# A change to a kernel

A Trainium2 kernel in raw Bass. Each change is traced through the code before it is run; then its result is given, and at the end why.

## The inputs

The reference program's inputs, by name, type and shape:

~~~text
x: float32 [4, 512, 128]
ctx_1024: float32 [4, 32, 128]
mask_Bx1xSxS2_ik1: int32 [4, 1, 512, 32]
g_xattn: float32 [4]
g_ffn: float32 [4]
L0_xattn_Wq: float32 [128, 128]
L0_xattn_bq: float32 [128]
L0_xattn_Wk: float32 [128, 128]
L0_xattn_bk: float32 [128]
L0_xattn_Wv: float32 [128, 128]
L0_xattn_bv: float32 [128]
L0_xattn_Wo: float32 [128, 128]
L0_xattn_bo: float32 [128]
L0_ffn_ln_scale: float32 [128]
L0_ffn_ln_bias: float32 [128]
L0_ffn_gate_w: float32 [8, 128]
L0_ffn_Wg: float32 [8, 128, 256]
L0_ffn_Wu: float32 [8, 128, 256]
L0_ffn_Wd: float32 [8, 256, 128]
L0_ffn_sWg: float32 [128, 256]
L0_ffn_sWu: float32 [128, 256]
L0_ffn_sWd: float32 [256, 128]
L1_xattn_ln1_g: float32 [128]
L1_xattn_ln1_b: float32 [128]
L1_xattn_ln2_g: float32 [128]
L1_xattn_ln2_b: float32 [128]
L1_xattn_Wq: float32 [128, 128]
L1_xattn_Wk: float32 [128, 128]
L1_xattn_Wv: float32 [128, 128]
L1_xattn_Wfc: float32 [128, 128]
L1_ffn_router_w: float32 [128, 8]
L1_ffn_w1: float32 [8, 128, 512]
L1_ffn_w2: float32 [8, 512, 128]
L1_ffn_bias: float32 [1, 1, 128]
L2_xattn_Wv: float32 [8, 8]
L2_xattn_Wk: float32 [8, 8]
L2_xattn_Wq: float32 [8, 8]
L2_xattn_Wout: float32 [128, 128]
L2_xattn_bout: float32 [128]
L2_ffn_router_w: float32 [8, 128]
L2_ffn_expert_bias: float32 [8]
L2_ffn_w1: float32 [8, 256, 128]
L2_ffn_w3: float32 [8, 256, 128]
L2_ffn_w2: float32 [8, 128, 256]
L2_ffn_sw1: float32 [2, 256, 128]
L2_ffn_sw3: float32 [2, 256, 128]
L2_ffn_sw2: float32 [2, 128, 256]
L3_xattn_Wq: float32 [128, 128]
L3_xattn_bq: float32 [128]
L3_xattn_Wv: float32 [128, 128]
L3_xattn_bv: float32 [128]
L3_ffn_Wr: float32 [128, 8]
L3_ffn_W1: float32 [8, 128, 512]
L3_ffn_b1: float32 [8, 512]
L3_ffn_W2: float32 [8, 512, 128]
L3_ffn_b2: float32 [8, 128]
~~~

## The kernel

This version passes the check below. Parts that the changes do not touch are left out, as marked.

~~~python
import concourse.bass as bass
from concourse import mybir
from contextlib import ExitStack
F32 = mybir.dt.float32
BF16 = mybir.dt.bfloat16
I32 = mybir.dt.int32
U32 = mybir.dt.uint32
ALU = mybir.AluOpType
ACT = mybir.ActivationFunctionType
AX = mybir.AxisListType
P = 128
B, S, D, KEYS = 4, 512, 128, 32
TOK = B * S
NTILE = TOK // P
NG = B
GT = S // P
HEADS, HD = 16, 8
HC = P // KEYS
NC = HEADS // HC
VW = HC * HD + HC
E = 8
EPS = 1e-5
LAYERS = 4
# ... lines 24 to 38 left out
def flamingo(nc, x_d, ctx_d, mask_d, cols_d, rows_d, attnw_d, small_d, w1_d, w2_d, b1_d, b2_d, out_d):
    ctx = ExitStack()
    with ctx:
# ... lines 42 to 46 left out
        ctx_sb = sb("ctx_sb", [P, D])
        ctxn = sb("ctxn", [P, D])
        ctxT = sb("ctxT", [P, P])
        ctxTn = sb("ctxTn", [P, P])
        ctxR = sb("ctxR", [P, 2, B, HC, KEYS])
        cols = sb("cols", [P, 10 + 4 * E])
        rows = sb("rows", [P, 5 * P + 8 + 8])
        attnw = sb("attnw", [P, 11, P])
        small = sb("small", [P, 3, HD])
        blockw = sb("blockw", [P, 3, P])
# ... lines 57 to 66 left out
        kblk = sb("kblk", [P, B, HEADS, KEYS])
        vblk = sb("vblk", [P, B, NC, VW])
        v3 = sb("v3", [KEYS, B, D])
# ... lines 70 to 72 left out
        prob = sb("prob", [P, 2, HEADS, KEYS])
        probT = sb("probT", [P, 2, NC, P])
# ... lines 75 to 78 left out
        stat = sb("stat", [P, 2 * GT, 6])
        mv = sb("mv", [P, 2 * GT, 2])
        rstd = sb("rstd", [P, 2 * GT])
# ... lines 82 to 85 left out
        router0 = sb("router0", [P, E])
        router0_b = sb("router0_b", [P, E])
        mx = sb("mx", [P, 2, HEADS])
        rinv = sb("rinv", [P, 2, HEADS])
        maskT = sb("maskT", [KEYS, TOK], BF16)
        every = sb("every", [KEYS, HEADS, KEYS], BF16)
        xfT = sb("xfT", [P, TOK])
        mask_i = xfT[0:KEYS, :].bitcast(I32)
# ... lines 94 to 101 left out
        place = sb("place", [P, GT, 2, E])
# ... lines 103 to 129 left out
        lgs = place[:, :, 0, :]
        ysb = xn2
        row = sb("row", [P, TURN], U32)
        ident = sb("ident", [P, P])
        headmask = sb("headmask", [P, HEADS])
        chunkmask = sb("chunkmask", [P, HC])
        before = sb("before", [P, P], BF16)
        onesb = sb("onesb", [P, P], BF16)
        ones = sb("ones", [1, P])
# ... lines 139 to 149 left out
        bank = [ctx.enter_context(nc.psum_tensor(f"bank{i}", [P, 512], F32)) for i in range(8)]
        slots = nc.dram_tensor("slots", [E * REGION, ROW], F32, kind="Internal").ap()
        slots1 = nc.dram_tensor("slots1", [SEG * CAP, ROW], F32, kind="Internal").ap()
        result = nc.dram_tensor("result", [2 * TOK, D], F32, kind="Internal").ap()
        C = {n: cols[:, i:i + 1] for i, n in enumerate(
            ["bq0", "bk0", "ln1_g", "ln1_b", "ln2_g", "ln2_b", "ffn_g", "ffn_b", "bq3", "bv3"])}
        router = [cols[:, 10 + E * l:10 + E * (l + 1)] for l in range(LAYERS)]
        R = {n: i * P for i, n in enumerate(["bv0", "bo0", "bo2", "bv3", "ffn1"])}
        ebias = rows[:, 5 * P:5 * P + E]
        gates = rows[:, 5 * P + E:5 * P + E + 8]
        WQ = [attnw[:, 0, :], attnw[:, 4, :], blockw[:, 0, :], attnw[:, 9, :]]
        WK = [attnw[:, 1, :], attnw[:, 5, :], blockw[:, 1, :], attnw[:, 10, :]]
        WV = [attnw[:, 2, :], attnw[:, 6, :], blockw[:, 2, :], attnw[:, 10, :]]
        WO = [attnw[:, 3, :], attnw[:, 7, :], attnw[:, 8, :], None]
        SCALE = [HD ** -0.5, HD ** -0.5, D ** -0.5, 1.0]
        ld_ctx = sem("ld_ctx")
        ld_x = sem("ld_x")
        ld_more_x = sem("ld_more_x")
        ld_small = sem("ld_small")
        ld_attn = sem("ld_attn")
        ld_mask = sem("ld_mask")
        ld_heads = sem("ld_heads")
# ... lines 172 to 174 left out
        blk_done = sem("blk_done")
        tg_done = sem("tg_done")
        names = [
            "c_stat", "c_root", "c_norm", "c_t", "c_T", "c_k", "c_kT", "c_v", "c_blk",
# ... lines 179 to 187 left out
        Z = {n: sem(n) for n in names}
# ... lines 189 to 201 left out
            return 16 * sum(len(range(q, TILES[i], n)) for i in range(l))
        def g_at(l, g):
            return l * NG + g
# ... lines 205 to 219 stand in the diff
        FIRST_PART = [20, 0, 24, 0]
        AHEAD = [4, 0, 2, 0]
        LATE_AT = [[], [], [-12] * 4 + [-11] * 3 + [-6] * 2 + [-5], []]
# ... lines 223 to 235 left out
        def last_step(l):
            return int(max(AT[l]["place"], AT[l]["scatter"] + 3) + 0.5) + PERIOD[l] * (NG - 1)
        def walk(l, tile, pieces, part=None):
            for s in range(int(min(AT[l].values())) - 1, last_step(l) + 1):
# ... lines 240 to 246 left out
                if part is not None and l and NSH[l - 1]:
                    for at, (g, i) in zip(LATE_AT[l - 1], late_parts(l - 1)):
                        if at == s:
# ... lines 250 to 265 left out
        def steps(tiles, step, engine=None):
# ... lines 267 to 270 left out
                step(s, e)
                e.pop(s - 2, None)
        block = ctx.enter_context(nc.Block())
# ... lines 274 to 283 stand in the diff
            sp.dma_start(attnw[:, 4:], attnw_d[:, 4:]).then_inc(ld_attn, 16)
            sp.dma_start(w1[0][:], w1_d[0]).then_inc(ld_w[0], 16)
            sp.dma_start(w2[0][:, 0:(E + 1) * 2], w2_d[0]).then_inc(ld_w[0], 16)
            sp.wait_ge(const, 1)
            sp.dma_start(slots1.rearrange("(t p) d -> p t d", p=P),
                         zeros[:].unsqueeze(1).to_broadcast([P, SEG * CAP // P, ROW])).then_inc(zero_done, 16)
            for h in range(HEADS):
                sp.dma_start(small[h * HD:(h + 1) * HD], small_d).then_inc(ld_heads, 16)
            for l in (1, 2):
                sp.dma_start(w1[l][:], w1_d[l]).then_inc(ld_w[l], 16)
                sp.dma_start(w2[l][:], w2_d[l]).then_inc(ld_w[l], 16)
            for l in range(LAYERS):
                src = slots1 if l == 1 else slots
                if l != 1:
                    npad = sum(1 for i in range(l + 1) if i != 1)
                    sp.wait_ge(Z["m_pad"], npad)
                    for r in numbers(mybir.EngineType.SP, pad_r, 0, E, E * REGION - P):
                        sp.dma_start(slots[bass.ds(r, P), :], zeros[:]).then_inc(padded, 16)
                    sp.wait_ge(padded, 16 * E * npad)
                else:
                    sp.wait_ge(zero_done, 16)
                sp.wait_ge(scat[l], 16 * TOPK[l] * NTILE)
                sp.wait_ge(Z["m_tab"], l + 1)
                base = tile_base(l)
                def load(s, r):
                    q = s % RING
                    if s >= RING:
                        sp.wait_ge(Z["t_x"], s + (base - RING + 1))
                        sp.wait_ge(Z["t_id"], s + (base - RING + 1))
                    sp.dma_start(xg[:, q, :], src[bass.ds(r, P), :]).then_inc(filled[q], 16)
# ... lines 314 to 318 left out
                for s in range(0, n, RING):
                    for i, r in enumerate(starts(s, min(RING, n - s))):
                        load(s + i, r)
                for q in range(RING):
                    sp.wait_ge(put[q], ring_base(l + 1, q))
                for g in range(NG):
                    for k in range(TOPK[l]):
                        r0 = k * TOK + g * S
                        sp.dma_start(pay[:, k, g * GT:(g + 1) * GT, 0:D],
                                     result[r0:r0 + S, :].rearrange("(t p) d -> p t d", p=P)).then_inc(back[g], 16)
                if l == 0:
                    sp.dma_start(w1[3][:, 0:E], w1_d[3]).then_inc(ld_w[3], 16)
                    sp.wait_ge(Z["s_y"], NG)
                    sp.dma_start(w2[3][:, 0:4 * E], w2_d[3]).then_inc(ld_w[3], 16)
                if l == 1:
                    sp.dma_start(b1[:], b1_d).then_inc(ld_w[3], 16)
                    sp.dma_start(b2, b2_d.to_broadcast([P, E * D])).then_inc(ld_w[3], 16)
            for g in range(NG):
                sp.wait_ge(Z["x_done"], g + 1)
                sp.dma_start(out_d[g * S:(g + 1) * S, :].rearrange("(t p) d -> p t d", p=P),
                             x[:, g * GT:(g + 1) * GT]).then_inc(out_done, 16)
            sp.wait_ge(out_done, 16 * NG)
        @block.gpsimd
        def _(pool):
            pool.memset(zeros[:], 0.0).then_inc(const, 1)
            pool.memset(ident[:], 0.0)
            pool.memset(headmask[:], 1.0)
# ... lines 346 to 348 left out
            pool.memset(ones[:], 1.0)
# ... lines 350 to 364 left out
            pool.affine_select(out=ident[:], in_=ident[:], compare_op=ALU.not_equal, fill=1.0, base=0,
# ... lines 366 to 370 left out
            pool.affine_select(out=every[:], in_=every[:], compare_op=ALU.not_equal, fill=1.0, base=0,
                               pattern=[[0, HEADS], [-1, KEYS]], channel_multiplier=1)
            pool.affine_select(out=headmask[:], in_=headmask[:], compare_op=ALU.is_ge, fill=0.0, base=0,
                               pattern=[[-HD, HEADS]], channel_multiplier=1)
            pool.affine_select(out=chunkmask[:], in_=chunkmask[:], compare_op=ALU.is_ge, fill=0.0, base=0,
                               pattern=[[-KEYS, HC]], channel_multiplier=1)
            pool.drain()
            pool.affine_select(out=headmask[:], in_=headmask[:], compare_op=ALU.is_ge, fill=0.0, base=HD - 1,
                               pattern=[[HD, HEADS]], channel_multiplier=-1)
            pool.affine_select(out=chunkmask[:], in_=chunkmask[:], compare_op=ALU.is_ge, fill=0.0, base=KEYS - 1,
                               pattern=[[KEYS, HC]], channel_multiplier=-1)
# ... lines 382 to 388 left out
            def roots(lo, hi, done, twice=False):
                pool.tensor_scalar(shift[:, lo:hi], mv[:, lo:hi, 0], -1.0, None, ALU.mult)
                if twice:
                    own(pool.tensor_scalar(rstd[:, lo:hi], mv[:, lo:hi, 1], 1 + EPS, EPS * EPS, ALU.mult, ALU.add))
                else:
                    own(pool.tensor_scalar(rstd[:, lo:hi], mv[:, lo:hi, 1], EPS, None, ALU.add))
                own(pool.tensor_tensor(rstd[:, lo:hi], rstd[:, lo:hi], minus_half[:, lo:hi], ALU.pow))
                pool.tensor_tensor(shift[:, lo:hi], shift[:, lo:hi], rstd[:, lo:hi],
# ... lines 397 to 402 left out
            def root_routed(l, g):
# ... lines 404 to 407 left out
                if l == 0:
                    if g:
                        pool.wait_ge(Z["r_pick"], g)
                    pool.tensor_scalar(spread0[:], mv[:, GT:, 1], EPS, None, ALU.add)
                    own(pool.tensor_scalar(rstd_twice[:], mv[:, GT:, 1], 1 + EPS, EPS * EPS, ALU.mult, ALU.add))
                    own(pool.tensor_tensor(rstd_twice[:], rstd_twice[:], minus_half[:, 0:GT], ALU.pow))
                    own(pool.tensor_tensor(again[:], spread0[:], rstd[:, GT:], ALU.mult))
                    pool.tensor_tensor(again[:], again[:], rstd_twice[:], ALU.mult).then_inc(Z["r_again"], 1)
            def scatter_rows(k, half):
                def scatter(l, g):
# ... lines 418 to 430 left out
                return scatter
            def context(l, g):
                pool.wait_ge(Z["c_stat"], 1)
                roots(GT, GT + 1, Z["c_root"])
            for l in range(LAYERS):
# ... lines 436 to 442 stand in the diff
                base = tile_base(l)
                for s in range(TILES[l]):
                    pool.wait_ge(Z["t_ysb"], s + (base + 1))
# ... lines 446 to 450 left out
                        bounds_check=2 * TOK - 1, oob_is_err=False).then_inc(put[s % RING], 16)
        @block.tensor
        def _(pe):
# ... lines 454 to 469 stand in the diff
                pe.matmul(out[:, 0:P], WK[l], src[:], start=True, stop=True).then_inc(Z["c_k"], 1)
# ... lines 471 to 490 stand in the diff
                        pe.matmul(bank[0][:].rearrange("p (t n) -> p t n", t=GT), onesb[:],
                                  onesb[:].unsqueeze(1).to_broadcast([P, GT, P]), start=True, stop=True)
                pe.wait_ge(Z["a_sc"], g_at(l, g) + 1)
                for t in range(GT):
                    last = pe.transpose(bank[0][:, t * P:(t + 1) * P], xn[:, t, :], ident[:])
                last.then_inc(Z["a_xt"], 1)
            def queries(l, g):
                pe.wait_ge(Z["a_xT"], g_at(l, g) + 1)
                if l == g == 0:
                    pe.wait_ge(ld_small, 16 * 3)
                pe.matmul(bank[0][:], WQ[l], xT[:], start=True, stop=True).then_inc(Z["a_q"], 1)
            def tile(l, s):
                if l == 3:
                    return
                if 0 <= s - 1 < NTILE:
                    n, N = s - 1, n_at(l, s - 1)
                    pe.wait_ge(Z["a_exp"], N + 1)
                    if N >= 1:
                        pe.wait_ge(Z["a_pT"], N)
                    pt = prob[:, n % 2].rearrange("p (c j) k -> p c (j k)", c=NC)
                    for c in range(NC):
                        last = pe.transpose(bank[4][:, c * P:(c + 1) * P], pt[:, c, :], ident[:])
                    last.then_inc(Z["a_pt"], 1)
                if 0 <= s - 3 < NTILE:
                    n, N = s - 3, n_at(l, s - 3)
                    pe.wait_ge(Z["a_oT"], N + 1)
                    if N >= 1:
                        pe.wait_ge(Z["a_x"], N)
                    if l != 1:
                        if n == 0:
                            pe.wait_ge(Z["bo_rows"], 1 + l // 2)
                        pe.matmul(bank[7][:, 0:P], onesb[:], bo_rows[:, l // 2, :], start=True, stop=False)
                    pe.matmul(bank[7][:, 0:P], oT[:, n % 2, :], WO[l], start=l == 1, stop=True).then_inc(Z["a_pr"], 1)
# ... lines 524 to 531 stand in the diff
                        pe.wait_ge(Z["s_x"], NG)
                    out = bank[2 + n % 2][:]
                    last = pe.matmul(out, qT[:, g % 2, n % GT * P:(n % GT + 1) * P],
# ... lines 535 to 539 left out
                if 0 <= s - 1 < NTILE:
                    n, N = s - 1, n_at(l, s - 1)
                    pe.wait_ge(Z["a_pT"], N + 1)
                    if N >= 1:
                        pe.wait_ge(Z["a_o"], N)
                    for c in range(NC):
# ... lines 546 to 548 left out
                if 0 <= s - 2 < NTILE:
                    n, N = s - 2, n_at(l, s - 2)
                    pe.wait_ge(Z["a_o"], N + 1)
                    if N >= 1:
                        pe.wait_ge(Z["a_oT"], N)
                    pe.transpose(bank[5][:, 0:P], o[:, n % 2, :], ident[:]).then_inc(Z["a_ot"], 1)
            def scores3(l, g):
# ... lines 556 to 561 stand in the diff
                                     kT[:, g * KEYS:(g + 1) * KEYS], start=True, stop=True)
                last.then_inc(Z["a_s"], 1)
            def transpose3(l, g):
                pe.wait_ge(Z["a_o"], n_at(3, g) + 1)
                pe.wait_ge(Z["a_pT"], n_at(3, g))
                for t in range(GT):
                    last = pe.transpose(bank[4][0:KEYS, t * P:(t + 1) * P], prob[:, 0, t, :], ident[:])
                last.then_inc(Z["a_pt"], 1)
            def values3(l, g):
                pe.wait_ge(Z["a_pT"], n_at(3, g) + 1)
                pe.wait_ge(Z["a_x"], n_at(3, g))
                for t in range(GT):
                    last = pe.matmul(bank[6][:, t * P:(t + 1) * P], probT[0:KEYS, 0, t, :], v3[:, g, :],
                                     start=True, stop=True)
# ... lines 576 to 581 stand in the diff
                    pe.wait_ge(Z["r_xT"], g_at(l, g))
                for t in range(GT):
                    last = pe.transpose(bank[1][:, t * P:(t + 1) * P], pay[:, 0, g * GT + t, 0:D], ident[:])
                last.then_inc(Z["r_xt"], 1)
            def logits(l, g):
# ... lines 587 to 589 left out
                src = xfT[:, g * S:(g + 1) * S]
                w = router[l] if l else router0[:]
                for t in range(GT):
                    last = pe.matmul(bank[BANK_R[l][1]][:, t * E:(t + 1) * E], src[:, t * P:(t + 1) * P], w,
                                     start=True, stop=True)
                last.then_inc(Z["r_lg"], 1)
            def ranks(l, g):
# ... lines 597 to 600 left out
                def add(out, w, counts, n, start=False, stop=False):
                    if l == 1:
                        return pe.matmul(out, w[:], counts.to_broadcast([P, n, 2, E]), start=start, stop=stop)
                    for k in range(TOPK[l]):
                        last = pe.matmul(out, w[:], counts[:, :, k:k + 1, :].to_broadcast([P, n, 2, E]),
                                         start=start and k == 0, stop=stop and k == TOPK[l] - 1)
                    return last
                pe.matmul(out, onesb[:], row_base[l == 1][:].unsqueeze(1).to_broadcast([P, GT, 2, E]), start=True, stop=False)
# ... lines 609 to 627 left out
            def shared(l, g, i):
                n = 2 * (NG * grown(NSH, l) + NSH[l] * g) + i
                if i < 2 * NSH[l]:
# ... lines 631 to 637 stand in the diff
                              start=True, stop=True)
                    pe.matmul(bank[4 + c][:], w1[l][:, E + j, (2 + c) * P:(3 + c) * P], xfT[:, g * S:(g + 1) * S],
                              start=True, stop=True).then_inc(Z["s_h"], 1)
# ... lines 641 to 654 left out
            def experts(l):
# ... lines 656 to 660 left out
                def transpose_x(k):
                    q = k % RING
                    pe.wait_ge(filled[q], 16 * (k // RING + 1) + ring_base(l, q))
                    pe.transpose(bank[k % 2][:, 0:P], xg[:, q, 0:D], ident[:]).then_inc(Z["t_x"], 1)
                def first(k, e):
# ... lines 666 to 670 left out
                    for c in range(WIDE // P):
                        last = pe.matmul(bank[2 + p][:, c * P:(c + 1) * P], weights[:, c * P:(c + 1) * P], xgT[:, p, :],
                                         start=True, stop=True)
# ... lines 674 to 681 stand in the diff
                        last = pe.matmul(bank[6 + k % 2][:, 0:D], hid[:, k % 2, c * P:(c + 1) * P],
                                         w2f[:, bass.ds(e * (nf * D) + c * D, D)], start=c == 0, stop=c == nf - 1)
                    last.then_inc(Z["t_y"], 1)
# ... lines 685 to 690 left out
                    if 0 <= k - 2 < n:
                        second(k - 2, e[k - 2])
                steps(n, step, (mybir.EngineType.PE, l))
# ... lines 694 to 702 stand in the diff
                    (at["tokens_r"], GROUPS, transpose_routed),
                    (at["logits"], GROUPS, logits),
                    (at["ranks"], GROUPS, ranks)], shared)
# ... lines 706 to 710 left out
        def _(act):
            act.wait_ge(const, 1)
            def preload(function):
# ... lines 714 to 742 stand in the diff
                                          scale=rstd[:, lo + t:lo + t + 1])
                last.then_inc(done, 1)
            def scale_tokens(l, g):
# ... lines 746 to 748 left out
                scale(lambda t: xn[:, t, :], lambda t: x[:, g * GT + t, :], 0, Z["a_sc"])
            def scale_routed(l, g):
                act.wait_ge(Z["r_root"], g_at(l, g) + 1)
                scale(lambda t: pay[:, 0, g * GT + t, 0:D], lambda t: x[:, g * GT + t, :], GT, Z["r_sc"])
            def copy_tokens(l, g):
# ... lines 754 to 756 left out
                if l == 1:
                    act.activation(xT[:], bank[0][:], ACT.Identity, bias=C["ln2_b"], scale=C["ln2_g"]).then_inc(Z["a_xT"], 1)
                else:
                    act.copy(xT[:], bank[0][:]).then_inc(Z["a_xT"], 1)
            def copy_queries(l, g):
                act.wait_ge(Z["a_q"], g_at(l, g) + 1)
                if l in (0, 3):
                    act.activation(qT[:, g % 2], bank[0][:], ACT.Identity,
                                   bias=C["bq0" if l == 0 else "bq3"]).then_inc(Z["a_qT"], 1)
                else:
                    act.copy(qT[:, g % 2], bank[0][:]).then_inc(Z["a_qT"], 1)
            def tile(l, s):
                if l == 3:
                    return
                if 0 <= s - 1 < NTILE:
                    n, N = s - 1, n_at(l, s - 1)
                    act.wait_ge(Z["a_pt"], N + 1)
                    if N >= 2:
                        act.wait_ge(Z["a_pv"], N - 1)
                    act.copy(probT[:, n % 2].rearrange("p c n -> p (c n)"), bank[4][:]).then_inc(Z["a_pT"], 1)
                if 0 <= s < NTILE:
                    act.wait_ge(Z["a_sub"], n_at(l, s) + 1)
                    act.activation(prob[:, s % 2], prob[:, s % 2], ACT.Exp, scale=SCALE[l]).then_inc(Z["a_exp"], 1)
                if 0 <= s - 2 < NTILE:
                    n, N = s - 2, n_at(l, s - 2)
                    act.wait_ge(Z["a_ot"], N + 1)
                    if N >= 2:
                        act.wait_ge(Z["a_pr"], N - 1)
                    act.copy(oT[:, n % 2, :], bank[5][:, 0:P]).then_inc(Z["a_oT"], 1)
            def exp3(l, g):
                act.wait_ge(Z["a_sub"], n_at(3, g) + 1)
                act.activation(prob[:, 0, 0:GT, :], prob[:, 0, 0:GT, :], ACT.Exp).then_inc(Z["a_exp"], 1)
            def copy3(l, g):
                act.wait_ge(Z["a_pt"], n_at(3, g) + 1)
                act.wait_ge(Z["a_pr"], n_at(3, g))
                act.copy(probT[0:KEYS, 0].rearrange("p t n -> p (t n)"), bank[4][0:KEYS, :]).then_inc(Z["a_pT"], 1)
            def copy_routed(l, g):
                act.wait_ge(Z["r_xt"], g_at(l, g) + 1)
                act.copy(xfT[:, g * S:(g + 1) * S], bank[1][:]).then_inc(Z["r_xT"], 1)
                if TOPK[l] == 2:
                    act.wait_ge(Z["r_sc"], g_at(l, g) + 1)
                    act.copy(pay[:, 1, g * GT:(g + 1) * GT, 0:D],
                             pay[:, 0, g * GT:(g + 1) * GT, 0:D]).then_inc(Z["r_rows"], 1)
            def exp_logits(l):
                act.wait_ge(Z["r_top"], l + 1)
                act.activation(ex[:], ex[:], ACT.Exp).then_inc(Z["r_ex"], 1)
            def shared(l, g, i):
# ... lines 804 to 809 left out
                elif l == 2 and (g, i) == late_parts(l)[-1]:
                    preload(ACT.Exp)
            def experts(l):
                base = tile_base(l)
                nf = FC[l]
                def copy_x(k):
                    act.wait_ge(Z["t_x"], k + (base + 1))
                    act.copy(xgT[:, k % 2, :], bank[k % 2][:, 0:P]).then_inc(Z["t_xT"], 1)
                def function(k, e):
# ... lines 819 to 828 left out
                    for c in range(nf):
                        last = act.activation(hid[:, p, c * P:(c + 1) * P], bank[2 + p][:, c * P:(c + 1) * P], ACT.Gelu,
                                              bias=b1[:, bass.ds(e * nf + c, 1)])
# ... lines 832 to 836 left out
                    if 0 <= k - 1 < n:
                        function(k - 1, e.get(k - 1))
                steps(n, step, (mybir.EngineType.Activation, l) if l == 3 else None)
# ... lines 840 to 848 stand in the diff
                    (0, three, exp3), (2, three, copy3),
                    (at["scale_r"], GROUPS, scale_routed),
                    (at["tokens_r"], GROUPS, copy_routed)], shared)
                exp_logits(l)
                if l in (1, 3):
                    preload(ACT.Gelu_apprx_tanh if l == 1 else ACT.Gelu)
# ... lines 855 to 859 left out
                if l < 2:
                    preload(ACT.Exp)
        @block.vector
        def _(dve):
            dve.wait_ge(const, 2)
            def statistics(g, lo, done):
                dve.drain()
                for t in range(GT):
                    dve.bn_stats(stat[:, lo + t, :], x[:, g * GT + t, :])
                dve.drain()
                for t in range(GT):
                    last = dve.bn_aggr(mv[:, lo + t, :], stat[:, lo + t, :])
                last.then_inc(done, 1)
            def stats(l, g):
                if g_at(l, g):
                    dve.wait_ge(Z["a_root"], g_at(l, g))
                if l == 0 and g < 2:
                    dve.wait_ge((ld_x, ld_more_x)[g], 16)
# ... lines 878 to 886 left out
            def prepare(l, g):
# ... lines 888 to 891 left out
            def bias_rows(i, name):
                dve.drain()
                dve.tensor_scalar(bo_left[:, 0], rows[:, R[name]:R[name] + P], 1.0 / KEYS, None, ALU.mult)
                dve.drain()
                for c in range(HC - 1):
                    dve.tensor_copy(bo_parts[:, c], bo_left[:, c])
                    dve.drain()
                    if c + 1 < HC - 1:
                        dve.tensor_tensor(bo_left[:, c + 1], bo_left[:, c], bo_parts[:, c], ALU.subtract)
                    if c == 0:
                        last = dve.tensor_scalar(bo_rows[:, i], bo_parts[:, 0], chunkmask[:, 0:1], None, ALU.mult)
                    else:
                        last = dve.scalar_tensor_tensor(bo_rows[:, i], bo_parts[:, c], chunkmask[:, c:c + 1], bo_rows[:, i],
                                                        ALU.mult, ALU.add)
# ... lines 906 to 933 stand in the diff
                        dve.tensor_copy(router0_b[:], bank[5][:, 3 * P:3 * P + E])
                    for b in range(B):
                        dve.tensor_tensor(kblk[:, b],
                                          kT[:, b * KEYS:(b + 1) * KEYS].unsqueeze(1).to_broadcast([P, HEADS, KEYS]),
                                          headmask[:].unsqueeze(2).to_broadcast([P, HEADS, KEYS]), ALU.mult)
                    dve.wait_ge(Z["c_v"], l + 1)
# ... lines 940 to 954 stand in the diff
                if 0 <= s - 4 < NTILE:
                    dve.wait_ge(Z["a_pr"], n_at(l, s - 4) + 1)
                    dve.scalar_tensor_tensor(x[:, s - 4, :], bank[7][:, 0:P], tg[:, l:l + 1], x[:, s - 4, :],
                                             ALU.mult, ALU.add).then_inc(Z["a_x"], 1)
                soft, norm = 0 <= s < NTILE, 0 <= s - 2 < NTILE
                if norm:
                    p, M = (s - 2) % 2, n_at(l, s - 2)
                    dve.wait_ge(Z["a_pv"], M + 1)
                    pv = bank[6][:, 0:NC * VW].rearrange("p (c w) -> p c w", c=NC)
                    dve.reciprocal(rinv[:, p, :].rearrange("p (c j) -> p c j", c=NC), pv[:, :, HC * HD:VW])
                if soft:
                    N = n_at(l, s)
                    dve.wait_ge(Z["a_s"], N + 1)
                    sc = bank[2 + s % 2][:].rearrange("p (h k) -> p h k", h=HEADS)
# ... lines 969 to 971 left out
                if norm:
                    if M >= 2:
                        dve.wait_ge(Z["a_ot"], M - 1)
                    dve.tensor_tensor(o[:, p, :].rearrange("p (c j d) -> p c j d", c=NC, j=HC),
                                      pv[:, :, 0:HC * HD].rearrange("p c (j d) -> p c j d", j=HC),
                                      rinv[:, p, :].rearrange("p (c j) -> p c j", c=NC).unsqueeze(3)
                                      .to_broadcast([P, NC, HC, HD]), ALU.mult).then_inc(Z["a_o"], 1)
                if soft:
                    if N >= 2:
                        dve.wait_ge(Z["a_pt"], N - 1)
                    dve.tensor_tensor(prob[:, s % 2], sc, mx[:, s % 2, :].unsqueeze(2).to_broadcast([P, HEADS, KEYS]),
                                      ALU.subtract).then_inc(Z["a_sub"], 1)
            def soft3(l, g):
                dve.wait_ge(Z["a_s"], n_at(3, g) + 1)
                dve.wait_ge(Z["a_pt"], n_at(3, g))
                sc = bank[2][:, 0:GT * KEYS].rearrange("p (t k) -> p t k", t=GT)
                dve.tensor_reduce(mx[:, 0, 0:GT], sc, AX.X, ALU.max)
                dve.drain()
                dve.tensor_tensor(prob[:, 0, 0:GT, :], sc, mx[:, 0, 0:GT].unsqueeze(2).to_broadcast([P, GT, KEYS]),
                                  ALU.subtract).then_inc(Z["a_sub"], 1)
            def norm3(l, g):
# ... lines 993 to 997 left out
                dve.tensor_tensor(prob[:, 0, 0:GT, :], prob[:, 0, 0:GT, :],
                                  rinv[:, 1, 0:GT].unsqueeze(2).to_broadcast([P, GT, KEYS]),
# ... lines 1000 to 1004 left out
            def pick(l, g):
# ... lines 1006 to 1011 left out
                if l == 2:
                    dve.tensor_tensor(lgs, lg, ebias.unsqueeze(1).to_broadcast([P, GT, E]), ALU.add)
# ... lines 1014 to 1022 left out
                dve.tensor_tensor(picks[:, g], iota_e[:].unsqueeze(1).unsqueeze(1).to_broadcast([P, GT, 2, E]),
                                  topi[:, :, 0:2].unsqueeze(3).to_broadcast([P, GT, 2, E]),
                                  ALU.is_equal).then_inc(Z["r_pick"], 1)
            def place_rows(l, g):
                dve.wait_ge(Z["r_rank"], g_at(l, g) + 1)
                rk = bank[BANK_R[l][2]][:, 0:GT * SEG].rearrange("p (t k e) -> p t k e", t=GT, k=2)
                if l == 1:
                    dve.tensor_tensor(place[:], rk, limit[:].unsqueeze(1).to_broadcast([P, GT, 2, E]), ALU.is_ge)
                    dve.drain()
                    dve.scalar_tensor_tensor(place[:], place[:], float(NOWHERE), rk, ALU.mult, ALU.add)
                    dve.drain()
                    rk = place[:]
                dve.tensor_tensor(place[:], rk, picks[:, g], ALU.mult)
                with nc.allow_low_precision(reason="counts up to 4, and whole numbers below 2 ** 24"):
# ... lines 1037 to 1039 left out
                    dve.tensor_reduce(pos[:, g * GT:(g + 1) * GT, :], place[:], AX.X, ALU.add).then_inc(Z["r_pos"], 1)
            def weights(l):
# ... lines 1042 to 1051 left out
                dve.tensor_tensor(wts[:], ex[:, :, 0:2], over[:].unsqueeze(2).to_broadcast([P, NTILE, 2]), ALU.mult)
                dve.drain()
                if l == 0:
# ... lines 1055 to 1060 left out
                    dve.tensor_tensor(wts[:], wts[:], over[:].unsqueeze(2).to_broadcast([P, NTILE, 2]), ALU.mult)
# ... lines 1062 to 1066 left out
            def tables(l):
                dve.tensor_tensor(ex[:], top[:], top[:, :, 0:1].to_broadcast([P, NTILE, 8]),
                                  ALU.subtract).then_inc(Z["r_top"], 1)
                if l == 1:
# ... lines 1071 to 1073 left out
                    dve.tensor_tensor(valid[:, 0:n].rearrange("p (e k j) -> p e k j", e=E, k=2),
                                      count[:].rearrange("p (k e) -> p e k", k=2).unsqueeze(3).to_broadcast([P, E, 2, CAP // P]),
# ... lines 1076 to 1086 left out
                dve.tensor_tensor(cmp1[:], cnt.unsqueeze(2).to_broadcast([P, E, NTILE]),
                                  slot128[:].unsqueeze(1).to_broadcast([P, E, NTILE]), ALU.is_gt)
# ... lines 1089 to 1092 left out
                dve.tensor_tensor(cmp2[:], upper[:], ntil[:].unsqueeze(1).to_broadcast([P, E, E]), ALU.mult)
# ... lines 1094 to 1096 left out
                dve.tensor_tensor(cumx[:], cum[:], ntil[:], ALU.subtract)
# ... lines 1098 to 1104 left out
                dve.tensor_tensor(ge_ex[:], ge_ex[:], ge_in[:], ALU.subtract)
                dve.tensor_scalar(te[:], te[:], float(E - 1), None, ALU.min)
                dve.drain()
                dve.tensor_tensor(tb[:], part[:], tb[:], ALU.subtract)
# ... lines 1109 to 1118 left out
                dve.tensor_scalar(diagonals[:, 0, 0:n], ident[:, 0:n], te[:], None, ALU.mult)
                dve.tensor_scalar(diagonals[:, 1, 0:n], ident[:, 0:n], start[:], None, ALU.mult)
                dve.tensor_scalar(diagonals[:, 2, 0:n], ident[:, 0:n], fill[:], float(P), ALU.mult,
# ... lines 1122 to 1183 left out
            def combine(l, g):
# ... lines 1185 to 1191 left out
                if l == 1:
                    xs = x[:, g * GT:(g + 1) * GT]
                    dve.tensor_tensor(xs, xs, brow[:].unsqueeze(1).to_broadcast([P, GT, D]), ALU.add)
                    dve.drain()
                if l == LAYERS - 1:
                    last.then_inc(Z["x_done"], 1)
            def combine_last(l, g):
                combine(l - 1, g)
# ... lines 1200 to 1212 stand in the diff
                if l == 3:
                    dve.wait_ge(ld_w[3], 16 * 4)
                tables(l)
                rest_of_parts(l, shared)
                experts(l)
            for g in range(NG):
                combine(LAYERS - 1, g)
def kernel(**inputs):
# ... lines 1221 to 1239 left out
    attnw = c(np.stack([a["L0_xattn_Wq"].T, a["L0_xattn_Wk"].T, a["L0_xattn_Wv"].T, a["L0_xattn_Wo"].T,
                        a["L1_xattn_Wq"], a["L1_xattn_Wk"], a["L1_xattn_Wv"], a["L1_xattn_Wfc"],
                        a["L2_xattn_Wout"].T, a["L3_xattn_Wq"], a["L3_xattn_Wv"]], axis=1))
    small = c(np.stack([a["L2_xattn_Wq"].T, a["L2_xattn_Wk"].T, a["L2_xattn_Wv"].T], axis=1))
    T = lambda w: w.transpose(0, 2, 1)
# ... lines 1245 to 1250 left out
    arrays = {"x": c(a["x"].reshape(TOK, D)), "ctx": c(a["ctx_1024"].reshape(B * KEYS, D)),
              "mask": c(a["mask_Bx1xSxS2_ik1"].reshape(TOK, KEYS).T), "cols": cols, "rows": rows, "attnw": attnw,
              "small": small, **{f"w1_{l}": w1[l] for l in range(LAYERS)}, **{f"w2_{l}": w2[l] for l in range(LAYERS)},
# ... lines 1254 to 1258 left out
    flamingo(nc, h["x"], h["ctx"], h["mask"], h["cols"], h["rows"], h["attnw"], h["small"],
             [h[f"w1_{l}"] for l in range(LAYERS)], [h[f"w2_{l}"] for l in range(LAYERS)], h["b1"], h["b2"], out)
    got = run_bass_kernel_spmd(nc, [{f"in_{n}": v for n, v in arrays.items()}], core_ids=[0])
    return got.results[0]["out_0"].reshape(B, S, D)
~~~

## The check

Each version is built for the chip and then run in the instruction-level simulator with its race detector on. The run must end, and the outputs must be finite and agree with the reference within bounds. A version can fail by a data race, a semaphore race, a deadlock, NaN or inf, wrong values, a read of memory that it has not written, or a refusal by the build. The simulator fills memory that was never written with NaN and refuses most reads of bytes that still belong to an earlier tile.

## Change 1, to the kernel above

~~~diff
--- before.py
+++ after.py
@@ -205,15 +205,17 @@
         def n_at(l, n):
             return l * NTILE + n
         PERIOD = [4, 4, 4, 3]
-        AT = [dict(combine=-8, stats=-8, scale=-7, tokens=-6, context=-5, queries=-3.5, stats_r=7, scale_r=7,
+        AT = [dict(combine=-8, stats=-8, scale=-5, tokens=-3, context_T=-8, context=-7, queries=-2,
+                   context_stat=1, context_root=2, context_norm=3, context_nT=5, stats_r=7, scale_r=7,
                    tokens_r=10, logits=10, pick=11, ranks=12, scatter=12,
-                   place=13, next_context=18),
+                   place=13),
               dict(combine=-9, stats=-7.5, scale=-7, tokens=-4, queries=-3, stats_r=7,
-                   scale_r=8, tokens_r=10, logits=10, pick=11, ranks=11, scatter=11, place=12, next_context=18),
+                   scale_r=8, tokens_r=10, logits=10, pick=11, ranks=11, scatter=11, place=12),
               dict(combine=-9, stats=-7, scale=-6, tokens=-5, queries=-4, stats_r=7, scale_r=8, tokens_r=9,
-                   logits=10, pick=11, ranks=12, scatter=12, place=13, next_context=20),
+                   logits=10, pick=11, ranks=12, scatter=12, place=13),
               dict(combine=-11.5, stats=-11.5, scale=-6, tokens=-5, queries=-5, stats_r=4, scale_r=5, tokens_r=7,
                    logits=8, pick=9, ranks=9, place=10, scatter=11)]
+        KEY_BANKS = [(5, 6), (0, 1), (0, 1), (0, 1)]
         BANK_R = [(1, 1, 1), (1, 1, 1), (1, 1, 1), (1, 3, 5)]
         GROUPS = range(NG)
         NSH = [1, 0, 2, 0]
@@ -274,10 +276,10 @@
         @block.sync
         def _(sp):
             x_rows = x_d.rearrange("(t p) d -> p t d", p=P)
+            sp.dma_start(x[:, 0:GT], x_rows[:, 0:GT]).then_inc(ld_x, 16)
             sp.dma_start(ctx_sb[:], ctx_d).then_inc(ld_ctx, 16)
-            sp.dma_start(x[:, 0:GT], x_rows[:, 0:GT]).then_inc(ld_x, 16)
+            sp.dma_start(attnw[:, 0:4], attnw_d[:, 0:4]).then_inc(ld_small, 16)
             sp.dma_start(cols[:], cols_d).then_inc(ld_small, 16)
-            sp.dma_start(attnw[:, 0:4], attnw_d[:, 0:4]).then_inc(ld_small, 16)
             sp.dma_start(rows[:], rows_d.to_broadcast([P, 5 * P + 16])).then_inc(ld_small, 16)
             sp.dma_start(x[:, GT:], x_rows[:, GT:]).then_inc(ld_more_x, 16)
             sp.dma_start(mask_i, mask_d).then_inc(ld_mask, 16)
@@ -436,7 +438,7 @@
                 at = AT[l]
                 walk(l, lambda l, s: None, [
                     (at["stats"], GROUPS, root),
-                    (at["context"] if l == 0 else 0, (0,) if l == 0 else (), context),
+                    *([(at["context_root"], (0,), context)] if l == 0 else []),
                     (at["stats_r"], GROUPS, root_routed),
                     *[(at["scatter"] + 2 * k + half, GROUPS, scatter_rows(k, half))
                       for k in range(TOPK[l]) for half in range(2)]])
@@ -454,16 +456,13 @@
             pe.wait_ge(const, 2)
             def context(l, g=0):
                 src = ctxTn if l == 1 else ctxT
-                out = bank[5]
+                out, values = bank[KEY_BANKS[l][0]], bank[KEY_BANKS[l][1]]
                 if l == 0:
-                    pe.wait_ge(ld_ctx, 16)
-                    pe.transpose(out[:, 0:P], ctx_sb[:], ident[:])
-                    pe.wait_ge(Z["c_norm"], 1)
-                    pe.transpose(out[:, P:2 * P], ctxn[:], ident[:]).then_inc(Z["c_t"], 1)
                     pe.wait_ge(Z["c_T"], 1)
                     pe.wait_ge(ld_small, 16 * 3)
                     pe.matmul(out[:, 3 * P:3 * P + E], C["ffn_b"].to_broadcast([P, P]), router[0], start=True, stop=True)
                 if l == 1:
+                    pe.wait_ge(Z["c_T"], 2)
                     pe.wait_ge(ld_attn, 16)
                 if l == 2:
                     pe.wait_ge(blk_done, 1)
@@ -471,20 +470,26 @@
                 if l < 3:
                     for b in range(B):
                         keys = ctxR[:, 1 if l == 1 else 0, b].rearrange("p j k -> p (j k)")
-                        last = pe.matmul(bank[6][:, b * P:(b + 1) * P], keys, WV[l], start=True, stop=l != 0)
+                        last = pe.matmul(values[:, b * P:(b + 1) * P], keys, WV[l], start=True, stop=l != 0)
                         if l == 0:
-                            last = pe.matmul(bank[6][:, b * P:(b + 1) * P], ones[:],
+                            last = pe.matmul(values[:, b * P:(b + 1) * P], ones[:],
                                              rows[0:1, R["bv0"]:R["bv0"] + P], start=False, stop=True)
                 else:
                     for b in range(B):
-                        pe.matmul(bank[6][0:KEYS, b * P:(b + 1) * P], src[:, b * KEYS:(b + 1) * KEYS], WV[l],
+                        pe.matmul(values[0:KEYS, b * P:(b + 1) * P], src[:, b * KEYS:(b + 1) * KEYS], WV[l],
                                   start=True, stop=False)
-                        last = pe.matmul(bank[6][0:KEYS, b * P:(b + 1) * P], ones[:, 0:KEYS],
+                        last = pe.matmul(values[0:KEYS, b * P:(b + 1) * P], ones[:, 0:KEYS],
                                          rows[0:1, R["bv3"]:R["bv3"] + P], start=False, stop=True)
                 last.then_inc(Z["c_v"], 1)
-            def next_context(l, g):
-                context(l + 1)
+            def context_T(l, g):
+                pe.wait_ge(ld_ctx, 16)
+                pe.transpose(bank[5][:, 0:P], ctx_sb[:], ident[:]).then_inc(Z["c_t"], 1)
+            def context_nT(l, g):
+                pe.wait_ge(Z["c_norm"], 1)
+                pe.transpose(bank[1][:, 0:P], ctxn[:], ident[:]).then_inc(Z["c_t"], 1)
             def transpose_tokens(l, g):
+                if l and g == 0:
+                    pe.wait_ge(Z["c_kT"], l + 1)
                 if l in (1, 2) and g == 0:
                     pe.wait_ge(back[0], 16 * sum(TOPK[:l]))
                     for i in range(WARM_UP):
@@ -524,8 +529,8 @@
                 if 0 <= s + 1 < NTILE:
                     n, N, g = s + 1, n_at(l, s + 1), (s + 1) // GT
                     pe.wait_ge(Z["a_qT"], g_at(l, g) + 1)
-                    if N == 0:
-                        pe.wait_ge(Z["c_blk"], 1)
+                    if n == 0:
+                        pe.wait_ge(Z["c_blk"], l + 1)
                     if N >= 2:
                         pe.wait_ge(Z["a_sub"], N - 1)
                     if n == 0 and l == 1:
@@ -556,6 +561,7 @@
                 pe.wait_ge(Z["a_qT"], g_at(l, g) + 1)
                 pe.wait_ge(Z["a_sub"], n_at(3, g))
                 if g == 0:
+                    pe.wait_ge(Z["c_blk"], 4)
                     pe.wait_ge(Z["s_x"], 2 * NG)
                 for t in range(GT):
                     last = pe.matmul(bank[2][:, t * KEYS:(t + 1) * KEYS], qT[:, g % 2, t * P:(t + 1) * P],
@@ -576,6 +582,8 @@
                 last.then_inc(Z["a_pr"], 1)
             def transpose_routed(l, g):
                 pe.wait_ge(Z["r_sc"], g_at(l, g) + 1)
+                if l == g == 0:
+                    pe.wait_ge(Z["c_T"], 2)
                 if g_at(l, g) and (l < 3 or g == 0):
                     pe.wait_ge(Z["r_pos"], g_at(l, g))
                 elif l == 3:
@@ -631,7 +639,6 @@
                     j, c = i // 2, i % 2
                     if g == 0 and i == 0:
                         pe.wait_ge(ld_w[l], 32)
-                        pe.wait_ge(Z["c_blk"], l + 2)
                     if n >= 2:
                         pe.wait_ge(Z["s_act"], n - 1)
                     pe.matmul(bank[2 + c][:], w1[l][:, E + j, c * P:(c + 1) * P], xfT[:, g * S:(g + 1) * S],
@@ -674,8 +681,6 @@
                     last.then_inc(Z["t_h"], 1)
                 def second(k, e):
                     pe.wait_ge(Z["t_hid"], k + (base + 1))
-                    if l == 1 and k == 0:
-                        pe.wait_ge(Z["c_blk"], l + 2)
                     if k >= 2:
                         pe.wait_ge(Z["t_ysb"], k + (base - 1))
                     for c in range(nf):
@@ -694,9 +699,11 @@
             for l in range(LAYERS):
                 three = GROUPS if l == 3 else ()
                 at = AT[l]
+                if l:
+                    context(l)
                 walk(l, tile, [
-                    (at["context"] if l == 0 else 0, (0,) if l == 0 else (), context),
-                    (at["next_context"] if l < 3 else 0, (0,) if l < 3 else (), next_context),
+                    *([(at["context_T"], (0,), context_T), (at["context"], (0,), context),
+                       (at["context_nT"], (0,), context_nT)] if l == 0 else []),
                     (at["tokens"], GROUPS, transpose_tokens),
                     (at["queries"], GROUPS, queries),
                     (0, three, scores3), (2, three, transpose3), (3, three, values3),
@@ -714,29 +721,31 @@
                 act.activation(unused[:], zeros[:, 0:1], function)
                 act.drain()
             def context(l, g=0):
-                src = bank[5]
+                src = bank[KEY_BANKS[l][0]]
                 if l == 0:
                     act.wait_ge(ld_small, 16 * 3)
                     act.activation(tg[:], gates, ACT.Tanh).then_inc(tg_done, 1)
-                    preload(ACT.Exp)
-                    act.wait_ge(Z["c_t"], 1)
-                    act.copy(ctxT[:], src[:, 0:P])
-                    act.activation(ctxTn[:], src[:, P:2 * P], ACT.Identity, bias=C["ln1_b"],
-                                       scale=C["ln1_g"])
-                    act.drain()
-                    for i, keys in enumerate((ctxT, ctxTn)):
-                        for b in range(B):
-                            last = act.copy(ctxR[:, i, b], keys[:, b * KEYS:(b + 1) * KEYS].unsqueeze(1)
-                                            .to_broadcast([P, HC, KEYS]))
-                    last.then_inc(Z["c_T"], 1)
                 act.wait_ge(Z["c_k"], l + 1)
                 if l in (0, 3):
                     act.activation(kT[:], src[:, 0:P], ACT.Identity,
                                    bias=C["bk0" if l == 0 else "bv3"]).then_inc(Z["c_kT"], 1)
                 else:
                     act.copy(kT[:], src[:, 0:P]).then_inc(Z["c_kT"], 1)
-            def next_context(l, g):
-                context(l + 1)
+            def repeat_keys(i, keys):
+                act.drain()
+                for b in range(B):
+                    last = act.copy(ctxR[:, i, b], keys[:, b * KEYS:(b + 1) * KEYS].unsqueeze(1)
+                                    .to_broadcast([P, HC, KEYS]))
+                last.then_inc(Z["c_T"], 1)
+            def context_T(l, g):
+                preload(ACT.Exp)
+                act.wait_ge(Z["c_t"], 1)
+                act.copy(ctxT[:], bank[5][:, 0:P])
+                repeat_keys(0, ctxT)
+            def context_nT(l, g):
+                act.wait_ge(Z["c_t"], 2)
+                act.activation(ctxTn[:], bank[1][:, 0:P], ACT.Identity, bias=C["ln1_b"], scale=C["ln1_g"])
+                repeat_keys(1, ctxTn)
             def scale(dst, src, lo, done):
                 for t in range(GT):
                     last = act.activation(dst(t), src(t), ACT.Identity, bias=shift[:, lo + t:lo + t + 1],
@@ -840,9 +849,11 @@
             for l in range(LAYERS):
                 three = GROUPS if l == 3 else ()
                 at = AT[l]
+                if l:
+                    context(l)
                 walk(l, tile, [
-                    (at["context"] if l == 0 else 0, (0,) if l == 0 else (), context),
-                    (at["next_context"] if l < 3 else 0, (0,) if l < 3 else (), next_context),
+                    *([(at["context_T"], (0,), context_T), (at["context"], (0,), context),
+                       (at["context_nT"], (0,), context_nT)] if l == 0 else []),
                     (at["scale"], GROUPS, scale_tokens),
                     (at["tokens"], GROUPS, copy_tokens),
                     (at["queries"], GROUPS, copy_queries),
@@ -906,28 +917,24 @@
                     if c + 1 < HC - 1:
                         dve.drain()
                 last.then_inc(Z["bo_rows"], 1)
+            def context_stat(l, g):
+                dve.wait_ge(ld_ctx, 16)
+                dve.bn_stats(stat[:, GT, :], ctx_sb[:])
+                dve.drain()
+                dve.bn_aggr(mv[:, GT, :], stat[:, GT, :]).then_inc(Z["c_stat"], 1)
+                dve.wait_ge(ld_small, 16 * 3)
+                dve.tensor_scalar(router0[:], router[0], C["ffn_g"], None, ALU.mult)
+                bias_rows(0, "bo0")
+            def context_norm(l, g):
+                dve.wait_ge(Z["c_root"], 1)
+                dve.tensor_scalar(ctxn[:], ctx_sb[:], mv[:, GT, 0:1], rstd[:, GT:GT + 1], ALU.subtract,
+                                  ALU.mult).then_inc(Z["c_norm"], 1)
+            def more_bias(l, g):
+                bias_rows(1, "bo2")
             def context(l, g=0):
                 if l == 0:
-                    dve.wait_ge(ld_ctx, 16)
-                    dve.bn_stats(stat[:, GT, :], ctx_sb[:])
-                    dve.drain()
-                    dve.bn_aggr(mv[:, GT, :], stat[:, GT, :]).then_inc(Z["c_stat"], 1)
-                    dve.wait_ge(Z["c_root"], 1)
-                    dve.tensor_scalar(ctxn[:], ctx_sb[:], mv[:, GT, 0:1], rstd[:, GT:GT + 1], ALU.subtract,
-                                      ALU.mult).then_inc(Z["c_norm"], 1)
                     dve.tensor_copy(vblk[:, :, :, HC * HD:VW].rearrange("p b c j -> p (b c) j"),
                                     chunkmask[:].unsqueeze(1).to_broadcast([P, B * NC, HC]))
-                    dve.wait_ge(ld_small, 16 * 3)
-                    dve.tensor_scalar(router0[:], router[0], C["ffn_g"], None, ALU.mult)
-                    bias_rows(0, "bo0")
-                    bias_rows(1, "bo2")
-                if l == 2:
-                    dve.wait_ge(ld_heads, 16 * HEADS)
-                    for i in range(3):
-                        last = dve.tensor_tensor(blockw[:, i, :].rearrange("p (h e) -> p h e", h=HEADS),
-                                                 small[:, i, :].unsqueeze(1).to_broadcast([P, HEADS, HD]),
-                                                 headmask[:].unsqueeze(2).to_broadcast([P, HEADS, HD]), ALU.mult)
-                    last.then_inc(blk_done, 1)
                 if l < 3:
                     dve.wait_ge(Z["c_kT"], l + 1)
                     if l == 0:
@@ -940,15 +947,20 @@
                     for b in range(B):
                         last = dve.tensor_tensor(
                             vblk[:, b, :, 0:HC * HD].rearrange("p c (j d) -> p c j d", j=HC),
-                            bank[6][:, b * P:(b + 1) * P].rearrange("p (c j d) -> p c j d", c=NC, j=HC),
+                            bank[KEY_BANKS[l][1]][:, b * P:(b + 1) * P].rearrange("p (c j d) -> p c j d", c=NC, j=HC),
                             chunkmask[:].unsqueeze(1).unsqueeze(3).to_broadcast([P, NC, HC, HD]), ALU.mult)
                     last.then_inc(Z["c_blk"], 1)
+                    if l == 1:
+                        dve.wait_ge(ld_heads, 16 * HEADS)
+                        for i in range(3):
+                            last = dve.tensor_tensor(blockw[:, i, :].rearrange("p (h e) -> p h e", h=HEADS),
+                                                     small[:, i, :].unsqueeze(1).to_broadcast([P, HEADS, HD]),
+                                                     headmask[:].unsqueeze(2).to_broadcast([P, HEADS, HD]), ALU.mult)
+                        last.then_inc(blk_done, 1)
                 else:
                     dve.wait_ge(Z["c_kT"], l + 1)
                     dve.wait_ge(Z["c_v"], l + 1)
-                    dve.tensor_copy(v3[:].rearrange("p b d -> p (b d)"), bank[6][0:KEYS, :]).then_inc(Z["c_blk"], 1)
-            def next_context(l, g):
-                context(l + 1)
+                    dve.tensor_copy(v3[:].rearrange("p b d -> p (b d)"), bank[KEY_BANKS[3][1]][0:KEYS, :]).then_inc(Z["c_blk"], 1)
             def tile(l, s):
                 if l == 3:
                     return
@@ -1200,13 +1212,14 @@
             for l in range(LAYERS):
                 three = GROUPS if l == 3 else ()
                 at = AT[l]
+                if l:
+                    context(l)
                 walk(l, tile, [
                     (0, three, soft3), (1, three, norm3), (4, three, into_x3),
                     (at["combine"], GROUPS if l else (), combine_last),
                     (at["stats"], GROUPS, stats),
-                    (at["context"] if l == 0 else 0, (0,) if l == 0 else (), context),
-                    (at["next_context"] if l < 3 else 0, (0,) if l < 3 else (), next_context),
-                    (1, (0,) if l == 0 else (), prepare),
+                    *([(at["context"], (0,), context), (at["context_stat"], (0,), context_stat),
+                       (at["context_norm"], (0,), context_norm), (4, (0,), prepare), (6, (0,), more_bias)] if l == 0 else []),
                     (at["stats_r"], GROUPS, stats_routed),
                     (at["pick"], GROUPS, pick),
                     (at["place"], GROUPS, place_rows)], shared)
~~~

### Trace

1. Hunks in order.
- AT: layer 0 gets context_T=-8, context=-7, scale=-5, tokens=-3, queries=-2, context_stat=1, context_root=2, context_norm=3, context_nT=5. next_context goes. KEY_BANKS is (5,6) for layer 0 and (0,1) after it.
- SP: x before ctx, attnw before cols; counts unchanged.
- Pool: the context root moves to step 2.
- PE: context uses KEY_BANKS. The transposes split into context_T (bank 5) and context_nT (bank 1). New waits are c_T 2, c_kT l+1, c_blk l+1 and c_blk 4. Waits on c_blk l+2 go from shared and second. context(l) runs before walk for l>=1.
- ACT: tanh stays in context; the copies move to context_T and context_nT through repeat_keys; context(l) leads each layer for l>=1.
- DVE: context_stat, context_norm and more_bias split off; blockw is built at l == 1; v3 and vblk read KEY_BANKS; prepare moves from 1 to 4.

2. DMA order. `ld_small` still gets three increments of 16, and every printed wait asks for 48, the full total. Swapping two of the three loads cannot let a reader pass early. `ld_x` and `ld_ctx` each have one DMA.

3. Layer 0 start, bank 5. PE step -8 waits ld_ctx and writes bank5[:, 0:P], c_t=1. ACT step -8 waits c_t 1, copies to ctxT, drains, fills ctxR[:, 0], c_T=1. PE step -7 waits c_T 1 before the router product at columns 384..391 and the key product at columns 0..127. Can the key product overwrite the transpose while ACT reads it? No: c_T is on a later ACT instruction, and the Trainium skill describes the ScalarE queue as strict FIFO, with a drain between here. ACT then reads bank 5 after c_k 1. DVE reads columns 384.. after c_kT 1. The next PE write to bank 5 is the tile transpose at s=2, behind a_o from DVE, which comes after that read.

4. Bank 6, layer 0. Each b does start=True on K rows, then start=False with the bv0 row, before the next b starts. The later start clears bits of the bank, but no group is open, so the sums stand. DVE reads after c_v 1 and increments c_blk. Tile n=0 waits `c_blk, l + 1` = 1 before scores, and the first pv product is later on PE. Closed.

5. Context norm chain. DVE step 1: ld_ctx, bn_stats to stat[:, 4], drain, bn_aggr to mv[:, 4], c_stat=1. Pool step 2 waits it and writes rstd[:, 4], c_root=1. DVE step 3 waits c_root and writes ctxn, c_norm=1. PE step 5 waits c_norm and writes bank1[:, 0:P], c_t=2. ACT step 5 waits c_t 2 and ends with c_T=2. Each wait points to an earlier step, or to the same step with context_nT ahead of tokens in both lists, so no cycle forms. Could column 4 be overwritten by stats_routed? That is DVE step 7, after step 3 on the same queue with the drains of `statistics` between, and Pool had already read mv before c_root. Closed.

6. Bank 1 in layer 0. The only other printed layer 0 users are the routed transposes and BANK_R (1,1,1). transpose_routed g=0 at step 10 now waits c_T 2, so the ACT read of bank 1 has finished. PE first reads ctxR[:, 1] and ctxTn in context(1), which also waits c_T 2.

7. Tile inputs that moved. router0 is written at DVE step 1 and read by PE logits at step 10. Is this ordered? PE at s=3 waits `bo_rows, 1`, incremented by DVE after router0. That closes it. bo_rows[:, 1] comes at step 6 and layer 2 waits for 2. bias_rows begins with a drain, so reuse of bo_left is safe on DVE; whether bo_left shares memory with another buffer is in lines left out.
tg is used by DVE at s=4. Even if prepare holds the tg_done wait and comes after tile, DVE context already waited c_kT 1, which ACT increments after tanh. The body of prepare is left out.

8. Later tokens in layer 0: scale at -5+4g, tokens -3+4g, queries -2+4g. For g=0 the queries run at -2 and the first scores at s=-1 wait a_qT 1. For g=1 tokens run at 1 into bank 0; has ACT finished reading q of g=0 there? PE waited a_qT 1 at s=-1. For g=1 scores n=4 come at s=3, after queries at 2; for g=2 tokens come at 5. For g=3 queries run at 10 and scores n=12 at s=11. qT[:, g%2] for g=2 is written at step 6, after scores of g=0 ended at s=2. The Pool root for g+1 at -4+4g comes after scale at -5+4g, so a wait on a_sc there would not cycle.

9. Layers 1 to 3, banks 0 and 1 after experts(l-1). experts transposes into bank[k%2], ACT copies it to xgT with t_xT. The wait in `first` is left out, but each first(k) multiplies xgT, which t_xT guards; the last one is for k=n-1, so both banks are read before PE leaves experts. Then context(l) writes bank 0 (keys) and bank 1 (values). ACT reads bank 0 after c_k l+1. The next PE write to bank 0, including warm-up, stands behind `c_kT, l + 1` at transpose_tokens g=0. DVE reads bank 1 and increments c_blk. The next PE write to bank 1 is the routed transpose, after the n=0 scores wait c_blk l+1, or scores3 waits 4. Closed for all three layers.

10. WAR on kblk, vblk and kT. DVE context(1) writes kblk after c_kT 2, which ACT gave after c_k 2, which PE gave after all layer 0 products. vblk waits c_v. kT is rewritten by ACT after c_k l+1, and PE had waited c_blk l during layer l-1, after DVE read kT. In layer 3 scores3 reads kT after c_blk 4, and DVE increments that only after `c_kT` 4. v3 is covered by the same count. Counts of c_k, c_kT, c_v and c_blk reach one per layer; each has one incrementing engine.

11. blockw. Built in DVE context(1) after ld_heads 16*HEADS, whose DMAs SP issues before its layer loop. blk_done=1 is waited in PE context(2), before WK[2], WV[2] and WQ[2]. context(1) itself uses attnw, so no cycle exists.

12. Removed waits. shared waited c_blk l+2 because next_context used banks 5 and 6; now context(l+1) runs after experts(l) and uses 0 and 1. Did the wait also protect banks 2 to 5 or 7 from tile reads? For tile 15, PE waits a_exp, a_pT, a_o and a_oT in tile, covering banks 2 to 6. Bank 7's last DVE read is at step 19; layer 0's removed wait reached only DVE step 18, so it gave no cover there. In layer 2 it reached step 20, but transpose_routed g=3 at step 21 waits r_sc 4, behind statistics of that x, before part step 24. In second, layer 1, experts come after all routing. A leftover c_blk 2 wait would have hung; it is gone from both places.

13. Deadlock at layer borders. PE, ACT and DVE each finish experts(l-1), then call context(l). PE needs c_T, ld_attn or blk_done, all earlier; ACT needs c_k; DVE needs c_kT and c_v, and in context(1) also ld_heads. No combine or late part stands before them. Late parts of layer 2 run inside walk 3 and use banks 2 to 5 in the printed lines.

14. Weighing. No fault follows from the printed lines. The riskiest new access is bank 0 and 1 for keys and values, closed by `pe.wait_ge(Z["c_kT"], l + 1)` and the c_blk waits; next is bank 1 in context_nT, closed by `pe.wait_ge(Z["c_T"], 2)`. Remaining doubt lies in the unseen bodies of prepare and walk and in possible aliases of bo_left. The forecast is a pass.

Verdict before the run: it passes the check (chance of passing: 84 in 100).

### Result

The version passed the check. It also gave the right result on a Trainium2 chip.

## Why change 1 passed

A near version failed with a data race:

~~~text
PsumBankConflict: PSUM bank conflict (core 0): Activation READ(bank5) and the earlier PE WRITE(bank5) both use PSUM bank 5, partitions 0-31, and nothing orders them: the earlier instruction is PE instruction #79 and engine Activation is only synchronized with PE instructions through #78.
Prior Instruction I-3009 :  PE Matmult wait:S[c_norm]>=1 out=[dt.float32@bank5_set+128:[[512, 128], [1, 128]]] in=[dt.float32@ident_set:[[128, 128], [1, 128]], dt.float32@ctxn_set:[[128, 128], [1, 128]]] start_tensor_calc=True stop_tensor_calc=True is_transpose=True tile_size=(128, 128) tile_position=(0, 0)  update:S[c_t]++1
[cut]
~~~

From that version to this one:

~~~diff
--- before.py
+++ after.py
@@ -216,5 +216,5 @@
               dict(combine=-11.5, stats=-11.5, scale=-6, tokens=-5, queries=-5, stats_r=4, scale_r=5, tokens_r=7,
                    logits=8, pick=9, ranks=9, place=10, scatter=11)]
-        KEY_BANKS = [(5, 6), (4, 5), (4, 5), (0, 1)]
+        KEY_BANKS = [(5, 6), (0, 1), (0, 1), (0, 1)]
         BANK_R = [(1, 1, 1), (1, 1, 1), (1, 1, 1), (1, 3, 5)]
         GROUPS = range(NG)
@@ -487,6 +487,8 @@
             def context_nT(l, g):
                 pe.wait_ge(Z["c_norm"], 1)
-                pe.transpose(bank[5][:, P:2 * P], ctxn[:], ident[:]).then_inc(Z["c_t"], 1)
+                pe.transpose(bank[1][:, 0:P], ctxn[:], ident[:]).then_inc(Z["c_t"], 1)
             def transpose_tokens(l, g):
+                if l and g == 0:
+                    pe.wait_ge(Z["c_kT"], l + 1)
                 if l in (1, 2) and g == 0:
                     pe.wait_ge(back[0], 16 * sum(TOPK[:l]))
@@ -495,6 +497,4 @@
                                   onesb[:].unsqueeze(1).to_broadcast([P, GT, P]), start=True, stop=True)
                 pe.wait_ge(Z["a_sc"], g_at(l, g) + 1)
-                if l == 3 and g == 0:
-                    pe.wait_ge(Z["c_kT"], 4)
                 for t in range(GT):
                     last = pe.transpose(bank[0][:, t * P:(t + 1) * P], xn[:, t, :], ident[:])
@@ -583,4 +583,6 @@
             def transpose_routed(l, g):
                 pe.wait_ge(Z["r_sc"], g_at(l, g) + 1)
+                if l == g == 0:
+                    pe.wait_ge(Z["c_T"], 2)
                 if g_at(l, g) and (l < 3 or g == 0):
                     pe.wait_ge(Z["r_pos"], g_at(l, g))
@@ -743,5 +745,5 @@
             def context_nT(l, g):
                 act.wait_ge(Z["c_t"], 2)
-                act.activation(ctxTn[:], bank[5][:, P:2 * P], ACT.Identity, bias=C["ln1_b"], scale=C["ln1_g"])
+                act.activation(ctxTn[:], bank[1][:, 0:P], ACT.Identity, bias=C["ln1_b"], scale=C["ln1_g"])
                 repeat_keys(1, ctxTn)
             def scale(dst, src, lo, done):
~~~

The easiest place to break was the second context transpose. It now runs at step 5 of layer 0, amid live tile work that uses bank 5. Each tile does `pe.transpose(bank[5][:, 0:P], o[:, n % 2, :], ident[:])`, and ACT reads it with `act.copy(oT[:, n % 2, :], bank[5][:, 0:P])` after `a_ot`.

The near version wrote `bank[5][:, P:2 * P]` after waiting only `c_norm`. The message names that write as PE instruction #79, with ACT synchronized only through #78. Instruction #78 is likely the o transpose of the same step and the reader likely the oT copy; the message prints neither. Disjoint columns do not help. The Trainium skill's PSUM page says two engines on one bank and quadrant collide whatever the address, so the rule stands in both the page and the message.

This version writes `bank[1][:, 0:P]`, which no printed tile code touches. The next printed writer of bank 1 is `transpose_routed`, and its first call waits `pe.wait_ge(Z["c_T"], 2)`, incremented after ACT's read. For layers 1 to 3, `pe.wait_ge(Z["c_kT"], l + 1)` holds bank 0, and the `c_blk` waits before the first scores hold bank 1.

The trace in hindsight. The forecast was right. Step 6 decided it: bank 1 is free until the routed transposes, which wait c_T 2.

Step 6 is false in "The only other printed layer 0 users": `experts` also transposes into `bank[k % 2]` in layer 0, though later in the queue.

Step 12 is false in "waits r_sc 4": for layer 2, g=3 the wait is g_at 11 plus 1, so 12. Its "leftover c_blk 2 wait" fits only `shared` in layer 0; `shared` in layer 2 asked for 4 and `second` in layer 1 for 3.

Step 9 rested on left-out lines of `first`, and steps 7 and 14 left `prepare`, `walk` and the `bo_left` aliases open. The passes show no fault from these in the simulator or in the chip run made.

To carry over. When a one-off transpose is moved into a running tile pipeline, list every engine that reads its PSUM bank at that step, whatever the columns, and find the wait that orders each read with the write.
